# A change to a kernel

A Trainium2 kernel in raw Bass. Each change is traced through the code before it is run; then its result is given, and at the end why.

## The inputs

From the reference program:

~~~python
kernel_name = 'mk_decoder_postln_d2_seqx_r8_5334b3'
~~~

The reference program's inputs, by name, type and shape:

~~~text
x: float32 [16, 128, 256]
ctx_2048: float32 [16, 128, 256]
L0_attn_W: float32 [512, 256]
L0_attn_b: float32 [512]
L0_xattn_ssm_kernel: float32 [16, 256]
L0_xattn_D: float32 [16]
L0_ffn_select_weight: float32 [8, 256, 8]
L0_ffn_select_mean_diff: float32 [8, 256]
L0_ffn_imp_center: float32 [8]
L0_ffn_imp_slope: float32 [8]
L0_ffn_lora_update: float32 [8, 256, 8]
L0_ffn_lora_degen: float32 [8, 256, 8]
L0_ffn_bias_w: float32 [8, 256]
L0_ffn_debias_w: float32 [8, 256]
L1_attn_Wq: float32 [256, 256]
L1_attn_Wk: float32 [64, 256]
L1_attn_Wv: float32 [64, 256]
L1_attn_Wo: float32 [256, 256]
L1_xattn_ln_w: float32 [256]
L1_xattn_ln_b: float32 [256]
L1_xattn_wq: float32 [2048, 256]
L1_xattn_wq_scale: float32 []
L1_xattn_q_in_scale: float32 [256]
L1_xattn_wqx: float32 [2048, 256]
L1_xattn_wqx_scale: float32 []
L1_xattn_qx_in_scale: float32 [256]
L1_xattn_wk: float32 [1024, 256]
L1_xattn_wk_scale: float32 []
L1_xattn_k_in_scale: float32 [256]
L1_xattn_wv: float32 [1024, 256]
L1_xattn_wv_scale: float32 []
L1_xattn_v_in_scale: float32 [256]
L1_xattn_w_kv_x: float32 [2048, 256]
L1_xattn_qln_w: float32 [128]
L1_xattn_qln_b: float32 [128]
L1_xattn_kln_w: float32 [128]
L1_xattn_kln_b: float32 [128]
L1_xattn_qxln_w: float32 [128]
L1_xattn_qxln_b: float32 [128]
L1_xattn_kxln_w: float32 [128]
L1_xattn_kxln_b: float32 [128]
L1_xattn_wproj: float32 [256, 4096]
L1_xattn_proj_w_scale: float32 []
L1_xattn_proj_in_scale: float32 []
L1_xattn_proj_smooth: float32 [4096]
L1_ffn_w_gate: float32 [256, 8]
L1_ffn_w1: float32 [8, 256, 512]
L1_ffn_w3: float32 [8, 256, 512]
L1_ffn_w2: float32 [8, 512, 256]
~~~

## The kernel

This version passes the check below. Parts that the changes do not touch are left out, as marked.

~~~python
# ... lines 1 to 3 stand in the diff
from contextlib import ExitStack
F32, F32R, BF16 = mybir.dt.float32, mybir.dt.float32r, mybir.dt.bfloat16
I32, U16 = mybir.dt.int32, mybir.dt.uint16
ACT = mybir.ActivationFunctionType
ALU = mybir.AluOpType
AX = mybir.AxisListType
B, S, C = 16, 128, 256
P = 128
CB = C // P
TOK = B * S
W512 = 512
NTG = TOK // W512
LN_EPS = 1e-5
WARM_UP = 8
CH, CD = 16, 8
NE0, NS0 = 8, 8
SEL, UPD = NE0 * NS0, NE0 * NS0
FW = SEL + UPD + NE0
HQ, HKV, HD = 16, 4, 16
G, D = 8, 128
UW = 4 * D
PAIRS = G // 2
PIECES = 2 * CB
FP8_MAX = 448.0
FP8_MIN_NORMAL = 2.0 ** -6
ROUND = 1.5 * 2.0 ** 20
E, I = 8, 512
IB = I // P
SOFTCAP = 30.0
PIECE = 2
UP_PIECES = 2 * E // PIECE
ROWS = 32
WARM_UNITS, WARM_PRODUCTS, WARM_AT_END, BY_PE = 4, 7, 10, (0, 2, 3, 7)
# ... lines 37 to 39 left out
for _name, _n in (("ab", 4), ("qw", 1), ("qb", 1), ("kw", 1), ("kb", 1), ("qxw", 1), ("qxb", 1),
                  ("kxw", 1), ("kxb", 1), ("lnw", 2), ("lnb", 2), ("sq", 2), ("sk", 2), ("sv", 2),
# ... lines 42 to 46 left out
class Links:
    def __init__(self, eng, sem):
        self.eng, self.sem, self.base, self.n, self.i, self.per = eng, sem, 0, 0, None, 0
# ... lines 50 to 54 left out
    def __call__(self, ins):
        ins.then_inc(self.sem, 1)
        self.n += 1
        at = self.base + self.n
        self.eng.wait_ge(self.sem, at if self.i is None else self.i * self.per + at)
        return ins
class Unit:
    def __init__(self, b, g, per, peeled, b_par, turn):
        self.b, self.g, self.n, self.peeled, self.b_par, self.turn = b, g, b * per + g, peeled, b_par, turn
    def before(self, k):
        return not self.peeled or self.n >= k
def skewed(eng, outer, per, stages, peel=1):
    def step(b, g, i=None, j=0):
        for stage, lag in stages:
            at, back = (g - lag) % per, -((g - lag) // per)
            if i is not None:
                stage(Unit(i * peel + (j - back), at, per, False, (j - back) % 2, i + (j - back) // 2))
            elif 0 <= b - back < outer:
                stage(Unit(b - back, at, per, True, (b - back) % 2, (b - back) // 2))
    loops = outer // peel - 1
    for b in range(peel):
        for g in range(per):
            step(b, g)
    if loops:
        with eng.Fori(1, loops + 1) as i:
            for j in range(peel):
                for g in range(per):
                    step(None, g, i, j)
    for b in range(peel * (loops + 1), outer):
        for g in range(per):
            step(b, g)
    for g in range(max(lag for _, lag in stages)):
        step(outer + g // per, g % per)
def build(nc, io, stop=99):
    ctx = ExitStack()
    with ctx:
        held = []
        def sem(name):
            held.append(nc.alloc_semaphore(name=name))
            return held[-1]
        def layer(f, *a, **k):
            f(*a, **k, **args)
            nc.clear_and_free_semaphores(list(held))
# ... lines 98 to 101 left out
        X = sbuf(ctx, "X", [P, B, C], F32)
        XT = sbuf(ctx, "XT", [P, CB, TOK], F32)
# ... lines 104 to 106 left out
        ps = [ctx.enter_context(nc.psum_tensor(f"ps{i}", [P, W512], F32)) for i in range(8)]
        def col(name, k=0):
            a = SMALL[name][0] + k
            return small[:, a:a + 1]
# ... lines 111 to 116 left out
        args = dict(nc=nc, io=io, sem=sem, sbuf=sbuf, X=X, XT=XT, small=small, ident=ident, ps=ps,
                    col=col, cols=cols)
# ... lines 119 to 149 left out
def norm_layer(tag, nc, io, sem, sbuf, X, XT, small, ident, ps, col, cols, from_channels=False,
# ... lines 151 to 153 left out
    HB = B // 2
    with ctx:
        st = stats if stats is not None else sbuf(ctx, tag + "_st", [P, B, 6], F32)
        total, diff, var, rstd, shift, power = (sbuf(ctx, f"{tag}_m{k}", [P, B], F32) for k in range(6))
# ... lines 158 to 173 left out
        with nc.Block() as block:
            if through:
                @block.sync
                def _(sp):
                    halves = [slice(half * HB, half * HB + HB) for half in range(2)]
                    for half, h in enumerate(halves):
                        sp.dma_start(X[:, h, :], through[0][half * HB * P:(half + 1) * HB * P, :].rearrange(
                            "(b p) c -> p b c", p=P)).then_inc(d_in[half], 16)
                    for half, h in enumerate(halves):
                        sp.wait_ge(s_norm, half * BY_DVE + BY_DVE)
                        sp.wait_ge(s_norma, half * 2 + 2)
# ... lines 185 to 191 left out
            def _(pe):
# ... lines 193 to 202 left out
                if back:
                    for tg in range(NTG):
                        half, odd = tg // 2, tg % 2
                        pe.wait_ge(s_norm, half * BY_DVE + (BY_DVE if odd else 4))
                        if odd:
                            pe.wait_ge(s_norma, half * 2 + 2)
# ... lines 209 to 215 left out
            def _(act):
                if early is not None:
                    early.pack(act)
                def evacuate(tg):
                    for k in range(CB):
                        act.wait_ge(s_back, tg * 2 + k + 1)
                        out, bank = XT[:, k, tg * W512:(tg + 1) * W512], ps[tg * 2 + k][:, :]
                        if affine:
                            ins = act.activation(out, bank, ACT.Identity, bias=col(affine[1], k), scale=col(affine[0], k))
                        else:
                            ins = act.activation(out, bank, ACT.Copy)
                        ins.then_inc(s_free, 1)
                for half in range(2):
                    act.wait_ge(s_shift, half + 1)
                    for b in range(half * HB + BY_DVE, half * HB + HB):
                        act.activation(dst[:, b, :], tile(b), ACT.Identity, bias=shift[:, b:b + 1],
                                       scale=rstd[:, b:b + 1]).then_inc(s_norma, 1)
# ... lines 233 to 239 left out
            def _(pool):
                pool.memset(power[:, :], -0.5).then_inc(s_cst, 1)
                pool.wait_ge(s_cst, 1)
                for half in range(2):
                    h = slice(half * HB, half * HB + HB)
                    pool.wait_ge(s_var, half + 1)
                    pool.tensor_tensor(rstd[:, h], var[:, h], power[:, h], ALU.pow).then_inc(s_rstd, 1)
# ... lines 247 to 249 left out
            def _(dve):
                link = Links(dve, s_link)
                def statistics(half):
                    if through:
                        dve.wait_ge(d_in[half], 16)
                    if stats is None:
                        for b in range(half * HB, half * HB + HB):
                            if from_channels and b % 2 == 0:
                                dve.wait_ge(s_tok, b // 2 + 1)
                            ins = dve.bn_stats(st[:, b, :], tile(b))
# ... lines 260 to 268 left out
                def scaling(half):
                    h = slice(half * HB, half * HB + HB)
                    dve.wait_ge(s_rstd, half + 1)
                    dve.scalar_tensor_tensor(shift[:, h], total[:, h], -0.5, rstd[:, h], ALU.mult, ALU.mult
                                             ).then_inc(s_shift, 1)
                    dve.wait_ge(s_shift, half + 1)
# ... lines 275 to 282 left out
def scan_layer(ct, d_ct, nc, io, sem, sbuf, X, XT, small, ident, ps, col, cols):
    ctx = ExitStack()
    with ctx:
# ... lines 286 to 291 left out
        s_id, s_mm, s_act, s_zero, s_scan, s_add = (sem("a_" + n) for n in
                                                    ("id", "mm", "act", "zero", "scan", "add"))
        with nc.Block() as block:
# ... lines 295 to 304 left out
            def _(pe):
                pe.wait_ge(d_w, 32)
                for tg in range(NTG):
# ... lines 308 to 310 left out
                    for m in range(4):
# ... lines 312 to 314 left out
                        mm.then_inc(s_mm, 1)
            @block.scalar
            def _(act):
                for tg in range(NTG):
                    if tg >= 2:
                        act.wait_ge(s_scan, 2 * (tg - 1))
                    for m in range(4):
                        act.wait_ge(s_mm, 4 * tg + m + 1)
                        out = (gate if m < CB else val)[:, tg % 2, m % CB, :]
                        act.activation(out, ps[(tg % 2) * 4 + m][:, :], ACT.Sigmoid if m < CB else ACT.Tanh,
                                       bias=col("ab", m)).then_inc(s_act, 1)
# ... lines 326 to 350 left out
def conv_layer(ct, d_c, nc, io, sem, sbuf, X, XT, small, ident, ps, col, cols):
    ctx = ExitStack()
    with ctx:
# ... lines 354 to 359 left out
        s_rev, s_tz, s_kv, s_mm, s_prod, s_red, s_add = (sem("b_" + n) for n in
                                                        ("rev", "tz", "kv", "mm", "prod", "red", "add"))
        d_raw, d_centred = [sem(f"b_raw{w}") for w in range(2 * PAIRS)], sem("b_centred")
        s_sum, s_mean, s_shift, s_fold = (sem("b_" + n) for n in ("sum", "mean", "shift", "fold"))
        HB = B // 2
# ... lines 365 to 367 left out
        def head(u):
            return u.b * 4 + u.g // 2
        with nc.Block() as block:
            @block.sync
            def _(sp):
                def load(u):
                    if u.g % 2 == 0:
                        if u.before(8):
                            sp.wait_ge(s_mm, u.n - 6)
# ... lines 377 to 383 left out
            def _(pool):
# ... lines 385 to 389 left out
                def products(u):
                    if u.before(2):
                        pool.wait_ge(s_mm, u.n - 1)
                    half = (u.g % 2) * HB
                    for k in range(CB):
                        c = ct_v[:, k, half:half + HB, bass.ds(head(u) * CD, CD)]
                        ins = pool.tensor_tensor(kv[:, u.g % 2, k, :].rearrange("p (b j i) -> p b j i", j=CD, i=CD),
                                                 c.unsqueeze(3).to_broadcast([P, HB, CD, CD]),
                                                 c.unsqueeze(2).to_broadcast([P, HB, CD, CD]), ALU.mult)
                    ins.then_inc(s_kv, 1)
                skewed(pool, CH // 4, 8, [(products, 0)])
            @block.tensor
            def _(pe):
                def conv(u):
                    pe.wait_ge(s_kv, u.n + 1)
                    if u.g % 2 == 0:
                        pe.wait_ge(s_tz, head(u) + 1)
# ... lines 407 to 411 left out
                    pe.matmul(hi[:, :], t[:, 0:P], kv[:, u.g % 2, 1, :], start=False, stop=True).then_inc(s_mm, 1)
                skewed(pe, CH // 4, 8, [(conv, 0)])
            @block.vector
            def _(dve):
# ... lines 416 to 422 left out
                def queries(u):
                    dve.wait_ge(s_mm, u.n + 1)
                    half = (u.g % 2) * HB
# ... lines 426 to 432 left out
                    for k in range(CB):
                        dve.wait_ge(s_prod, 2 * u.n + 1 + k)
                        o = res_v[:, k, half:half + HB, bass.ds(head(u) * CD, CD)]
                        dve.tensor_reduce(o, prod[:, k, :].rearrange("p (b j i) -> p b j i", j=CD, i=CD),
                                          AX.X, ALU.add).then_inc(s_red, 1)
                skewed(dve, CH // 4, 8, [(diagonal, 0), (queries, 3)])
                dve.wait_ge(s_red, 4 * CH)
                dve.tensor_tensor(XT[:, :, :], XT[:, :, :], res[:, :, :], ALU.add).then_inc(s_add, 1)
                dve.wait_ge(s_add, 1)
def routed_layer(nc, io, sem, sbuf, X, XT, small, ident, ps, col, cols):
    ctx = ExitStack()
    with ctx:
# ... lines 445 to 458 left out
        mx = sbuf(ctx, "mx", [P, B], F32)
# ... lines 460 to 466 left out
        s_one, s_pr, s_cm, s_cst, s_mm, s_u, s_z, s_ex, s_mk, s_t, s_te, s_o, s_x, s_link = (
            sem("c_" + n) for n in ("one", "pr", "cm", "cst", "mm", "u", "z", "ex", "mk", "t", "te", "o", "x", "link"))
        def over(a, n):
            return a.unsqueeze(2).to_broadcast([P, B, n])
        with nc.Block() as block:
# ... lines 472 to 482 left out
            def _(pool):
                pool.memset(ones[:, :], 1.0)
                for n in range(NE0):
                    ins = pool.memset(prio[:, n:n + 1], float(NE0 - n))
                ins.then_inc(s_one, 1)
                pool.memset(pad[:, :], 0.0).then_inc(s_pad, 1)
            @block.tensor
            def _(pe):
# ... lines 491 to 497 left out
                for b in range(B):
                    for k in range(CB):
                        mm = pe.matmul(ps[b // 2][:, (b % 2) * C:(b % 2) * C + FW], XT[:, k, b * S:(b + 1) * S],
                                       wf[:, k, :], start=(k == 0), stop=(k == CB - 1))
                    if b % 2:
                        mm.then_inc(s_mm, 1)
# ... lines 504 to 508 left out
                for b in range(B):
                    pe.wait_ge(s_te, b // 4 + 1)
                    if b >= 8 and b % 2 == 0:
                        pe.wait_ge(s_x, b - 6)
                    mm = pe.matmul(ps[4 + (b // 2) % 4][:, (b % 2) * C:(b % 2 + 1) * C], mkt[:, b, :], lw[:, :],
                                   start=True, stop=True)
                    if b % 2:
                        mm.then_inc(s_o, 1)
            @block.scalar
            def _(act):
                for b in range(B):
                    ins = act.activation(sq[:, b, :], X[:, b, :], ACT.Square, accum_out=xx[:, b:b + 1])
                ins.then_inc(s_sq, 1)
                act.wait_ge(s_z, 1)
                act.activation(gt[:, :, :], sc[:, :, :], ACT.Exp, scale=-1.0).then_inc(s_ex, 1)
# ... lines 524 to 528 left out
            def _(dve):
# ... lines 530 to 543 left out
                for q in range(B // 2):
                    dve.wait_ge(s_mm, q + 1)
# ... lines 546 to 548 left out
                    ins = dve.tensor_copy(xm[:, 2 * q:2 * q + 2, :], bank[:, :, SEL + UPD:FW])
                link(ins)
# ... lines 551 to 553 left out
                link(dve.tensor_reduce(sc[:, :, :], s2.rearrange("p b (n s) -> p b n s", s=NS0), AX.X, ALU.add))
# ... lines 555 to 557 left out
                link(dve.reciprocal(xm[:, :, :], xm[:, :, :]))
# ... lines 559 to 564 left out
                dve.wait_ge(s_ex, 1)
                link(dve.tensor_scalar(gt[:, :, :], gt[:, :, :], 1.0, None, ALU.add))
                link(dve.reciprocal(gt[:, :, :], gt[:, :, :]))
                link(dve.tensor_reduce(mx[:, :], gt[:, :, :], AX.X, ALU.max))
                link(dve.tensor_tensor(eq[:, :, :], gt[:, :, :], over(mx[:, :], NE0), ALU.is_ge))
                link(dve.tensor_tensor(eq[:, :, :], eq[:, :, :],
                                       prio[:, :].unsqueeze(1).to_broadcast([P, B, NE0]), ALU.mult))
                link(dve.tensor_reduce(pm[:, :], eq[:, :, :], AX.X, ALU.max))
                link(dve.tensor_tensor(eq[:, :, :], eq[:, :, :], over(pm[:, :], NE0), ALU.is_equal))
                link(dve.tensor_scalar(keep[:, :], mx[:, :], -1.0, 2.0, ALU.mult, ALU.add))
                link(dve.tensor_tensor(mk[:, :, UPD:UPD + NE0], eq[:, :, :], over(mx[:, :], NE0), ALU.mult))
                for h in range(2):
                    bs = slice(h * 8, h * 8 + 8)
                    ins = dve.tensor_tensor(mk[:, bs, 0:UPD].rearrange("p b (n s) -> p b n s", s=NS0),
                                            u_[:, bs, SEL:SEL + UPD].rearrange("p b (n s) -> p b n s", s=NS0),
                                            mk[:, bs, UPD:UPD + NE0].unsqueeze(3).to_broadcast([P, 8, NE0, NS0]), ALU.mult)
                ins.then_inc(s_mk, 1)
                for b in range(B):
                    dve.wait_ge(s_o, b // 2 + 1)
                    dve.scalar_tensor_tensor(X[:, b, :], X[:, b, :], keep[:, b:b + 1],
                                             ps[4 + (b // 2) % 4][:, (b % 2) * C:(b % 2 + 1) * C],
                                             ALU.mult, ALU.add).then_inc(s_x, 1)
                dve.wait_ge(s_x, B)
class CausalWeights:
    def __init__(self, ctx, sbuf, nc):
        self.wq = sbuf(ctx, "d_wq", [P, CB, C], F32)
        self.wk = sbuf(ctx, "d_wk", [P, CB, P], F32)
        self.wv = sbuf(ctx, "d_wv", [P, CB, HKV * HD], F32)
        self.wo = sbuf(ctx, "d_wo", [P, 2, C], F32)
        self.wide_q = sbuf(ctx, "wide_q", [P, CB, HQ // HKV * P], F32)
        self.wide_k = sbuf(ctx, "wide_k", [P, CB, P], F32)
        self.identb = sbuf(ctx, "identb", [P, P], BF16)
        self.mask = sbuf(ctx, "mask", [P, HQ // HKV, P], BF16)
# ... lines 598 to 600 left out
        self.LOADS = 16 * (3 + HKV)
    def load(self, sp, io):
        for name, dst in (("d_wq", self.wide_q), ("d_wk", self.wide_k), ("d_wv", self.wv)):
            sp.dma_start(dst[:, :, :], io[name].rearrange("(k p) n -> p k n", p=P)).then_inc(self.loaded, 16)
        for h in range(HKV):
            sp.dma_start(self.wo[h * 32:(h + 1) * 32, :, :],
                         io["d_wo"][h * 64:(h + 1) * 64, :].rearrange("(t r) n -> r t n", r=32)).then_inc(self.loaded, 16)
    def pack(self, act):
        act.wait_ge(self.loaded, self.LOADS)
        for k in range(CB):
            for r in range(2):
                wide = self.wide_q[:, k, :].rearrange("p (t r h s) -> p r t h s", t=2, r=2, h=HKV)[:, r, :, :, 0:HD]
                act.activation(self.wq[:, k, :].rearrange("p (t h r d) -> p r t h d", t=2, h=HKV, r=2)[:, r, :, :, :],
                               wide, ACT.Copy).then_inc(self.packed, 1)
        for r in range(2):
            act.activation(self.wk[:, :, :].rearrange("p k (h r d) -> p r k h d", h=HKV, r=2)[:, r, :, :, :],
                           self.wide_k[:, :, :].rearrange("p k (h s) -> p k h s", h=HKV)[:, :, :, 0:HD],
                           ACT.Copy).then_inc(self.packed, 1)
    def fill(self, pool):
        pool.memset(self.v[:, :, :, :], 0.0).then_inc(self.zeroed, 1)
        pool.memset(self.mask[:, :, :], 0.0).then_inc(self.zeroed, 1)
        pool.memset(self.identb[:, :], 0.0).then_inc(self.zeroed, 1)
        pool.wait_ge(self.zeroed, 3)
        pool.affine_select(out=self.mask[:, :, :], in_=self.mask[:, :, :], compare_op=ALU.is_ge, fill=-1e30,
                           base=0, pattern=[[0, HQ // HKV], [-1, P]], channel_multiplier=1).then_inc(self.filled, 1)
        pool.affine_select(out=self.identb[:, :], in_=self.identb[:, :], compare_op=ALU.not_equal, fill=1.0,
                           base=0, pattern=[[-1, P]], channel_multiplier=1).then_inc(self.filled, 1)
class Batch:
    def __init__(self, b):
        self.b, self.n, self.par = b, b, b % 2
def causal_layer(held_weights, row_stats, quant, nc, io, sem, sbuf, X, XT, small, ident, ps, col, cols):
    ctx = ExitStack()
    with ctx:
        QB = HQ // HKV
        ROWS = P // HKV
        own = held_weights
        identb, mask, v = own.identb, own.mask, own.v
        side = sbuf(ctx, "side", [P, 2, HKV], F32)
        side1 = sbuf(ctx, "side1", [P, 2], F32)
        qt = sbuf(ctx, "qt_", [P, 2, 2, P], F32)
        kd = sbuf(ctx, "kd", [P, 2, 2, P], F32)
        neg = sbuf(ctx, "neg", [P, 2, HKV, QB], F32)
        pr = sbuf(ctx, "d_pr", [P, 2, HKV, QB, P], F32)
        tot = sbuf(ctx, "d_tot", [P, 2, HKV, QB], F32)
        rec = sbuf(ctx, "rec", [P, 2, HKV, QB], F32)
# ... lines 646 to 665 stand in the diff
        def head(u, h):
            return HKV * u.b + h + 1
        def batches(stages):
            for step in range(B + max(lag for _, lag in stages)):
                for stage, lag in stages:
                    if 0 <= step - lag < B:
                        stage(Batch(step - lag))
        with nc.Block() as block:
            @block.sync
            def _(sp):
                weights.load(sp, 0)
                weights.load_rows(sp, 0)
            @block.gpsimd
            def _(pool):
                def normalise(h):
                    def stage(u):
                        pool.wait_ge(s_rc, head(u, h))
                        pool.tensor_tensor(pr[:, u.par, h, :, :], pr[:, u.par, h, :, :],
                                           rec[:, u.par, h, :].unsqueeze(2).to_broadcast([P, QB, P]), ALU.mult
                                           ).then_inc(s_pn, 1)
                    return stage
                def low(u):
                    i = u.b - 4
                    if 0 <= i < PIECES:
                        weights.low(pool, 0, i)
                    elif PIECES <= i < PIECES + 2:
                        weights.rows_low(pool, 0, i - PIECES)
                def deviations(u):
                    pool.wait_ge(s_mean, u.b + 1)
                    r, q, variance = first[:, u.b:u.b + 1], second[:, u.b:u.b + 1], mean_var[:, u.b, 1:2]
                    pool.tensor_scalar(r, variance, LN_EPS, None, ALU.add).then_inc(s_step, 1)
                    pool.wait_ge(s_step, 4 * u.b + 1)
                    pool.tensor_tensor(r, r, power[:, :], ALU.pow).then_inc(s_first, 1)
                    pool.wait_ge(s_first, u.b + 1)
                    pool.tensor_tensor(q, variance, r, ALU.mult).then_inc(s_step, 1)
                    pool.wait_ge(s_step, 4 * u.b + 2)
                    pool.tensor_tensor(q, q, r, ALU.mult).then_inc(s_step, 1)
                    pool.wait_ge(s_step, 4 * u.b + 3)
                    pool.tensor_scalar(q, q, LN_EPS, None, ALU.add).then_inc(s_step, 1)
                    pool.wait_ge(s_step, 4 * u.b + 4)
                    pool.tensor_tensor(q, q, power[:, :], ALU.pow).then_inc(s_second, 1)
                pool.memset(power[:, :], -0.5).then_inc(s_power, 1)
                pool.wait_ge(s_power, 1)
                batches([(deviations, 4), (low, 1)] + [(normalise(h), 2) for h in range(HKV)])
            @block.tensor
            def _(pe):
# ... lines 712 to 714 left out
                def project(u):
                    x = XT[:, :, u.b * S:(u.b + 1) * S]
                    if u.b >= 1:
                        pe.wait_ge(s_q, u.b)
                        pe.wait_ge(s_k, u.b)
                        pe.wait_ge(s_v, u.b)
                    for t in range(2):
                        for k in range(CB):
                            pe.matmul(bP[:, t * P:(t + 1) * P], own.wq[:, k, t * P:(t + 1) * P], x[:, k, :],
                                      start=(k == 0), stop=(k == CB - 1))
                    for k in range(CB):
                        pe.matmul(bP[:, KEYS:KEYS + P], own.wk[:, k, :], x[:, k, :], start=(k == 0), stop=(k == CB - 1))
                    for k in range(CB):
                        mm = pe.matmul(bP[:, VALUES:VALUES + HKV * HD], x[:, k, :], own.wv[:, k, :],
                                       start=(k == 0), stop=(k == CB - 1))
                    mm.then_inc(s_mm, 1)
                def masks(heads):
                    def stage(u):
                        for h in heads:
                            if u.b >= 1:
                                pe.wait_ge(s_ex, HKV * (u.b - 1) + h + 1)
                            pe.matmul(bS[h][:, :], identb[:, :], mask[:, :, :].rearrange("p t k -> p (t k)"),
                                      start=True, stop=False)
                    return stage
                def scores(u):
                    pe.wait_ge(s_q, u.b + 1)
                    pe.wait_ge(s_k, u.b + 1)
                    for t in range(2):
                        for h in range(HKV):
                            mm = pe.matmul(bS[h][:, t * C:(t + 1) * C], qt[rows(h), u.par, t, :],
                                           kd[rows(h), u.par, :, :].rearrange("p r k -> p (r k)"), start=False, stop=(t == 1))
                    mm.then_inc(s_s, 1)
                def turn(heads):
                    def stage(u):
# ... lines 749 to 756 stand in the diff
                    return stage
# ... lines 758 to 769 stand in the diff
                        for h in range(HKV):
                            mm = pe.matmul(bF[rows(h), 0:C], v[:, u.b % 3, :, :].rearrange("p r n -> p (r n)")[
                                :, r * P + h * ROWS:r * P + (h + 1) * ROWS], pt[:, h, :, r, :], start=(r == 0), stop=(r == 1))
                    mm.then_inc(s_c, 1)
                def out(u):
                    pe.wait_ge(s_cc, u.b + 1)
# ... lines 776 to 783 stand in the diff
                def values(u):
                    act.wait_ge(s_mm, u.b + 1)
                    act.wait_ge(s_q, u.b + 1)
                    if u.b >= 3:
                        act.wait_ge(s_c, u.b - 2)
                    act.activation(v[:, u.b % 3, :, 0:P].rearrange("p r (h s) -> p r h s", h=HKV)[:, :, :, 0:HD],
                                   bP[:, VALUES:VALUES + HKV * HD].rearrange("p (h d) -> p h d", h=HKV).unsqueeze(1)
# ... lines 791 to 800 stand in the diff
                def high(u):
                    i = u.b - 4
                    if 0 <= i < PIECES:
                        weights.high(act, 0, i)
                    elif PIECES <= i < PIECES + 2:
                        weights.rows_high(act, 0, i - PIECES)
                def rows_scaled(u):
                    act.wait_ge(s_normed, u.b + 1)
                    act.wait_ge(s_second, u.b + 1)
# ... lines 810 to 816 stand in the diff
                                  ).then_inc(s_side, 1)
                dve.wait_ge(s_side, 1)
                dve.tensor_reduce(side1[:, :], side[:, :, :], AX.X, ALU.add).then_inc(s_side, 1)
                quant.constants(dve, col, cols)
                dve.wait_ge(s_side, 2)
                def queries(u):
                    if u.b >= 2:
                        dve.wait_ge(s_s, u.b - 1)
                    dve.tensor_scalar(qt[:, u.par, :, :].rearrange("p t s -> p (t s)"), bP[:, 0:C], float(HD) ** -0.5, None,
                                      ALU.mult).then_inc(s_q, 1)
                def keys(u):
                    dve.wait_ge(s_mm, u.b + 1)
                    if u.b >= 2:
                        dve.wait_ge(s_s, u.b - 1)
                    dve.tensor_tensor(kd[:, u.par, :, :], bP[:, KEYS:KEYS + P].unsqueeze(1).to_broadcast([P, 2, P]),
                                      side1[:, :].unsqueeze(2).to_broadcast([P, 2, P]), ALU.mult).then_inc(s_k, 1)
# ... lines 833 to 840 stand in the diff
                        dve.wait_ge(s_ex, head(u, h))
                        if u.b >= 2:
                            dve.wait_ge(s_pn, HKV * (u.b - 2) + h + 1)
                        dve.reciprocal(rec[:, u.par, h, :], tot[:, u.par, h, :]).then_inc(s_rc, 1)
                    return stage
                def turned(h):
                    def stage(u):
                        n = turn_no[h, u.b]
                        dve.wait_ge(s_tp, n + 1)
                        if u.b >= 1:
# ... lines 851 to 863 stand in the diff
                def row_normed(u):
                    dve.wait_ge(s_first, u.b + 1)
                    dve.tensor_scalar(X[:, u.b, :], X[:, u.b, :], mean_var[:, u.b, 0:1], first[:, u.b:u.b + 1],
                                      ALU.subtract, ALU.mult).then_inc(s_normed, 1)
                def context(u):
                    dve.wait_ge(s_c, u.b + 1)
                    if u.b >= 2:
                        dve.wait_ge(s_o, u.b - 1)
                    dve.tensor_copy(cxt[:, u.par, :, :].rearrange("p t s -> p (t s)"), bF[:, 0:C]).then_inc(s_cc, 1)
                def residual(u):
                    dve.wait_ge(s_o, u.b + 1)
                    dve.tensor_tensor(X[:, u.b, :], X[:, u.b, :], bF[:, C:2 * C], ALU.add).then_inc(s_x, 1)
# ... lines 876 to 885 stand in the diff
    total = sbuf(ctx, "head_sums", [P, 2, PIECES, 4], F32)
    for w in range(2 * PAIRS):
        cross, p = divmod(w, PAIRS)
        act.dma_start(st[:, w, :, :], io["wcross" if cross else "wself"][2 * p:2 * p + 2, :, :].rearrange(
            "g (k p) n -> p (g k) n", p=P)).then_inc(d_raw[w], 16)
    for j, (si, sw) in enumerate((("sq", "wsq"), ("sk", "wsk"), ("sv", "wsv"), ("sqx", "wsqx"))):
        act.activation(fold[:, j, :], cols(si), ACT.Copy, scale=col(sw)).then_inc(s_fold, 1)
    act.wait_ge(s_fold, 4)
    heads = [(i, h) for i in range(PIECES) for h in range(4 if i < CB else 2)]
    for w in range(2 * PAIRS):
        cross = w // PAIRS
        act.wait_ge(d_raw[w], 16)
        for i, h in heads:
            x = st[:, w, i, h * D:(h + 1) * D]
            j = 1 if i >= CB else 3 if cross else 0
            scale = 1.0 if cross and i >= CB else fold[:, j, i % CB:i % CB + 1]
            act.activation(x, x, ACT.Copy, scale=scale, accum_out=total[:, w % 2, i, h:h + 1]).then_inc(s_sum, 1)
        for i in range(CB, PIECES):
            if not cross:
                x = st[:, w, i, 2 * D:UW]
                act.activation(x, x, ACT.Copy, scale=fold[:, 2, i % CB:i % CB + 1]).then_inc(s_shift, 1)
        act.wait_ge(s_sum, len(heads) * (w + 1))
        act.activation(total[:, w % 2, 0:CB, :], total[:, w % 2, 0:CB, :], ACT.Copy, scale=-1.0 / D).then_inc(s_mean, 1)
        act.activation(total[:, w % 2, CB:PIECES, 0:2], total[:, w % 2, CB:PIECES, 0:2], ACT.Copy, scale=-1.0 / D
                       ).then_inc(s_mean, 1)
        act.wait_ge(s_mean, 2 * w + 2)
        for i, h in heads:
            x = st[:, w, i, h * D:(h + 1) * D]
            act.activation(x, x, ACT.Identity, bias=total[:, w % 2, i, h:h + 1]).then_inc(s_shift, 1)
        act.wait_ge(s_shift, len(heads) * (w + 1) + CB * min(w + 1, PAIRS))
        act.dma_start(io["centred"][w, :, :, :], st[:, w, :, :]).then_inc(d_centred, 16)
    act.wait_ge(d_centred, 16 * 2 * PAIRS)
class Weights:
    def __init__(self, tag, quant, first, io, sem, sbuf, ctx):
        self.quant, self.first, self.io = quant, first, io
# ... lines 921 to 924 left out
    def count(self, w, i, pieces=PIECES):
        return (w - self.first) * pieces + i + 1
# ... lines 927 to 930 left out
    def load(self, sp, w):
        if w > self.first:
            sp.wait_ge(self.s_lo, self.count(w - 1, PIECES - 1))
        sp.dma_start(self.st[:, :, :], self.io["centred"][w, :, :, :]).then_inc(self.d_w, 16)
    def load_rows(self, sp, w):
        if w > self.first:
# ... lines 937 to 940 left out
    def high(self, act, w, i):
        act.wait_ge(self.d_w, 16 * (w - self.first) + 16)
# ... lines 943 to 947 left out
    def rows_high(self, act, w, i):
        act.wait_ge(self.d_p, 16 * (w - self.first) + 16)
# ... lines 950 to 954 left out
class Quant:
# ... lines 956 to 964 left out
    def constants(self, dve, col, cols):
        for j, si in enumerate(("sq", "sk", "sv", "sqx")):
            dve.reciprocal(self.inv[:, j, :], cols(si))
        dve.reciprocal(self.invsm[:, :], cols("smooth"))
        dve.tensor_scalar(self.pscale[:, :], col("pin"), col("pw"), None, ALU.mult)
        for h, names in enumerate((("qw", "qb", "kw", "kb"), ("qxw", "qxb", "kxw", "kxb"))):
            for j, name in enumerate(names):
                k = (float(D) ** -0.5 if j < 2 else 1.0) * (1.0 if j % 2 else float(D) ** 0.5)
                ins = dve.tensor_scalar(self.aff[:, h, j:j + 1], col(name), k, None, ALU.mult)
        return ins
def quant_layer(row_stats, quant, rows_stored, nc, io, sem, sbuf, **args):
    args = dict(nc=nc, io=io, sem=sem, sbuf=sbuf, **args)
    XT, cols, col = args["XT"], args["cols"], args["col"]
# ... lines 978 to 983 left out
def round_codes(ctx, xq, quant, nc, io, sem, sbuf, X, XT, small, ident, ps, col, cols):
# ... lines 985 to 993 left out
    s_y, s_clamp, s_power, s_magic, s_signs, s_z, s_acted, s_copied = (
        sem("e_" + n) for n in ("y", "clamp", "power", "magic", "signs", "z", "acted", "copied"))
# ... lines 996 to 999 left out
    with nc.Block() as block:
# ... lines 1001 to 1009 left out
        def _(pe):
            pe.wait_ge(s_signs, 4)
            for n in range(N):
                for q in range(TILES):
# ... lines 1014 to 1016 left out
                    elif n >= 2:
# ... lines 1018 to 1023 left out
        def _(act):
            def scaled(n):
                if n >= 3:
                    act.wait_ge(s_z, (n - 2) * TILES)
                act.activation(y[:, n % 3, :], XT[:, n % CB, :], ACT.Copy,
                               scale=quant.inv[:, n // CB, n % CB:n % CB + 1]).then_inc(s_y, 1)
# ... lines 1030 to 1039 left out
        def _(dve):
            halves = [slice(h * HALF, (h + 1) * HALF) for h in range(2)]
            def round_up(n):
# ... lines 1043 to 1045 left out
                for i, h in enumerate(halves):
                    dve.wait_ge(s_clamp, 2 * n + i + 1)
                    dve.tensor_scalar(p2[:, n % 2, h].bitcast(U16), y[:, n % 3, h].bitcast(U16), 0x7F80, None,
                                      ALU.bitwise_and).then_inc(s_power, 1)
                if n >= 2:
                    dve.wait_ge(s_z, (n - 1) * TILES)
                for i, h in enumerate(halves):
                    dve.wait_ge(s_power, 2 * n + i + 1)
# ... lines 1054 to 1069 left out
        self.slot, self.par, self.place = self.w % 2, n % 2, n % 4
# ... lines 1071 to 1073 left out
    for step in range(units + max(lag for _, lag in stages)):
        for stage, lag in stages:
            if 0 <= step - lag < units:
                stage(Pair(step - lag))
def attention(xq, row_stats, quant, rows_stored, nc, io, sem, sbuf, X, XT, small, ident, ps, col, cols):
    ctx = ExitStack()
    QW = 2 * D
    HEADS = 4
# ... lines 1082 to 1087 left out
    with ctx:
# ... lines 1089 to 1092 left out
        half = sbuf(ctx, "half", [P, 6], F32)
# ... lines 1094 to 1100 left out
        neg = sbuf(ctx, "neg_", [P, 2, HEADS], F32)
# ... lines 1102 to 1110 left out
        scale = sbuf(ctx, "row_scale", [P, B], F32)
        s_row, s_mean, s_spread, s_scale, s_normed = (sem("u_" + n) for n in ("row", "mean", "spread", "scale", "normed"))
# ... lines 1113 to 1115 left out
        (s_cst, s_chi, s_clo, s_q, s_kv, s_stat, s_var, s_rstd, s_qn, s_kvn, s_tq, s_tk, s_qt, s_kt, s_sc, s_neg,
         s_ex, s_rec, s_pn, s_tp, s_pt, s_o, s_y, s_yc, s_p2, s_m, s_t, s_z, s_w, s_x) = (sem(f"u_{n}") for n in names)
        bQ, bKV, bTQ, bTK, bS, bR, bO, bW = ps
        def columns(j, b):
            return xq[:, j, :, b * S:(b + 1) * S]
        def context(u, after):
# ... lines 1122 to 1126 left out
        with nc.Block() as block:
            @block.sync
            def _(sp):
# ... lines 1130 to 1133 left out
                def load_context(u):
# ... lines 1135 to 1139 left out
                    sp.dma_start(raw[:, b % 4, :, :], io["ctxT"].rearrange("(k p) n -> p k n", p=P)[
                        :, :, b * S:(b + 1) * S]).then_inc(d_c[b % 4], 16)
                def store_rows(u):
                    if not u.last:
                        return
                    sp.wait_ge(s_normed, u.b + 1)
                    for name in ("rows_x", "sums"):
                        sp.dma_start(io[name][u.b * S:(u.b + 1) * S, :], X[:, u.b, :]).then_inc(rows_stored, 16)
                in_steps([(load_weights, 0), (load_context, 0), (store_rows, 7)])
            @block.tensor
            def _(pe):
                pe.wait_ge(s_cst, 3)
                def queries(u):
# ... lines 1153 to 1160 left out
                    mm.then_inc(s_q, 1)
# ... lines 1162 to 1196 left out
                def scores(u):
                    pe.wait_ge(s_qt, u.n + 1)
                    pe.wait_ge(s_kt, u.n + 1)
                    if u.n >= 1:
                        pe.wait_ge(s_ex, u.n)
# ... lines 1202 to 1205 left out
                def turn_p(u):
                    pe.wait_ge(s_pn, u.n + 1)
# ... lines 1208 to 1211 left out
                    mm.then_inc(s_tp, 1)
                def values(u):
# ... lines 1214 to 1219 left out
                    mm.then_inc(s_o, 1)
                def output(u):
                    pe.wait_ge(s_z, u.n + 1)
                    if u.n >= 1:
                        pe.wait_ge(s_x, u.n)
# ... lines 1225 to 1242 left out
            def _(act):
# ... lines 1244 to 1261 left out
                def turned_q(u):
# ... lines 1263 to 1266 left out
                    act.activation(qkt[:, u.par, 0:HEADS, :], bTQ[:, :].rearrange("p (h s) -> p h s", h=HEADS),
                                   ACT.Identity, bias=a[:, 1:2], scale=a[:, 0:1]).then_inc(s_qt, 1)
                def turned_k(u):
# ... lines 1270 to 1273 left out
                    act.activation(qkt[:, u.par, HEADS:HEADS + 2, :], bTK[:, 0:2 * S].rearrange("p (h s) -> p h s", h=2),
                                   ACT.Identity, bias=a[:, 3:4], scale=a[:, 2:3]).then_inc(s_kt, 1)
                def exps(u):
# ... lines 1277 to 1279 left out
                    for h in range(HEADS):
                        ins = act.activation(pr[:, u.par, h, :], bS[:, h * S:(h + 1) * S], ACT.Exp,
                                             bias=neg[:, u.par, h:h + 1], accum_out=tot[:, u.par, h:h + 1])
# ... lines 1283 to 1288 left out
                def scaled(u):
# ... lines 1290 to 1292 left out
                    for h in range(HEADS):
                        head = HEADS * u.w + h
                        ins = act.activation(y[:, u.par, h * S:(h + 1) * S], bO[:, h * S:(h + 1) * S], ACT.Copy,
                                             scale=invsm[:, head:head + 1])
# ... lines 1297 to 1350 left out
            def _(dve):
# ... lines 1352 to 1389 left out
                def power(u):
# ... lines 1391 to 1401 left out
                def residual(u):
# ... lines 1403 to 1408 left out
                def row_moments(u):
# ... lines 1410 to 1412 left out
                def row_normed(u):
# ... lines 1414 to 1424 left out
        self.high = sbuf(ctx, "w_high", [P, 2, E, 2 * I], F32R)
# ... lines 1426 to 1440 left out
        for half in range(2):
# ... lines 1442 to 1503 left out
def moe_layer(experts, nc, io, sem, sbuf, X, XT, small, ident, ps, col, cols):
    ctx = ExitStack()
    NT = moe_tiles()
    low, high, w2 = experts.low, experts.high, experts.w2
# ... lines 1508 to 1510 left out
    with ctx:
# ... lines 1512 to 1519 left out
        lg, ex, p_, one, two, mask, pos, count, all_ones, tri, ones, past, lane = buf[:13]
        at_tile, values = buf[13:15], buf[15:17]
# ... lines 1522 to 1531 left out
        mx = sbuf(ctx, "f_mx", [P, B], F32)
# ... lines 1533 to 1538 left out
        row = sbuf(ctx, "f_row", [P, 2, B], F32)
# ... lines 1540 to 1558 left out
        fall, spread_, power, rstd, shift = (sbuf(ctx, "f_" + n, [P, B], F32) for n in ("fall", "spread", "power", "rstd", "shift"))
        s_stats, s_mean, s_fall, s_rstd, s_shift, s_by_act, s_by_dve = (sem("f_" + n) for n in (
# ... lines 1561 to 1567 left out
        turns = ps[1:5]
# ... lines 1569 to 1573 left out
        def chunks(q):
            i, e = experts.place(q)
            first = BY_PE.index(q) * PIECE * CB
            return [(first + n * CB + k, (i, e.start + n, slice(k * I, (k + 1) * I))) for n in range(PIECE) for k in range(CB)]
        with nc.Block() as block:
# ... lines 1579 to 1674 left out
            def _(act):
                act.activation(minus[:, :], ident[:, :], ACT.Copy, scale=-1.0).then_inc(s_minus, 1)
                logits = ps[6][:, :].rearrange("p (i j e) -> p j i e", i=4, e=ROWS)[:, :, :, 0:E]
                act.activation(lg[:, :, :].rearrange("p (j i) e -> p j i e", i=4), logits, ACT.Tanh,
                               scale=1.0 / SOFTCAP).then_inc(s_th, 1)
# ... lines 1680 to 1710 left out
                for q in range(QUARTERS):
                    act.wait_ge(s_shift, q + 1)
                    for b in by_act(q):
                        act.activation(X[:, b, :], X[:, b, :], ACT.Identity, bias=shift[:, b:b + 1],
                                       scale=rstd[:, b:b + 1]).then_inc(s_by_act, 1)
                act.wait_ge(s_by_act, sum(len(by_act(q)) for q in range(QUARTERS)))
            @block.gpsimd
            def _(pool):
                pool.iota(token_i[:, :], pattern=[[P, B]], base=-TOK, channel_multiplier=1).then_inc(s_token, 1)
                for n in range(E):
                    ins = pool.memset(prio[:, n:n + 1], float(E - n))
# ... lines 1722 to 1756 left out
            def _(dve):
# ... lines 1758 to 1854 left out
                def moments(q):
# ... lines 1856 to 1859 left out
                    for b in range(4 * q, 4 * q + 4):
                        ins = dve.bn_aggr(mean_var[:, b, :], stats[:, b, :])
# ... lines 1862 to 1873 left out
def _launch_arrays(i):
# ... lines 1875 to 1898 left out
    QB, PAD = HQ // HKV, P // HKV
# ... lines 1900 to 1907 left out
    side = lambda w: w.reshape(w.shape[0], -1, C)
# ... lines 1909 to 1929 left out
~~~

## The check

Each version is built for the chip and then run in the instruction-level simulator with its race detector on. The run must end, and the outputs must be finite and agree with the reference within bounds. A version can fail by a data race, a semaphore race, a deadlock, NaN or inf, wrong values, a read of memory that it has not written, or a refusal by the build. The simulator fills memory that was never written with NaN and refuses most reads of bytes that still belong to an earlier tile. The race detector takes semaphore waits and drains, with what follows from them, as order. Queue order serves between TensorE's matmuls and transposes, except in the row-tile case below; on another engine it does not order a compute instruction's write after an earlier compute instruction's read, whatever the distance. It also counts as data races, when nothing orders them, two engines on one PSUM bank and 32-partition quadrant, reads included; two matmuls from different row tiles of one tiling mode into one bank and quadrant; and two Pool instructions in which different Q7 cores both read or both write the same 16 partitions, the cores being counted from each operand's start partition. A wait on an engine's compute instruction covers its earlier compute instructions. Most reads of SBUF or PSUM bytes last written under another tensor's name are refused, padding included.

## Change 1, to the kernel above

~~~diff
--- before.py
+++ after.py
@@ -1,3 +1,4 @@
+import itertools
 import numpy as np
 import concourse.bass as bass
 from concourse import mybir
@@ -646,20 +647,26 @@
         pt = sbuf(ctx, "pt_", [P, HKV, 2, 2, P], F32)
         cxt = sbuf(ctx, "cxt", [P, 2, 2, P], F32)
         weights = Weights("sw_", quant, 0, io, sem, sbuf, ctx)
-        (s_side, s_mm, s_k, s_q, s_v, s_s, s_mx, s_ex, s_rc, s_pn, s_tp, s_cp, s_c, s_cc, s_o,
-         s_x) = (sem("d_" + n) for n in ("side", "mm", "k", "q", "v", "s", "mx", "ex", "rc", "pn",
+        (s_side, s_mm, s_k, s_q, s_v, s_s, s_half, s_mx, s_ex, s_rc, s_pn, s_tp, s_cp, s_c, s_cc, s_o,
+         s_x) = (sem("d_" + n) for n in ("side", "mm", "k", "q", "v", "s", "half", "mx", "ex", "rc", "pn",
                                          "tp", "cp", "c", "cc", "o", "x"))
         mean_var = sbuf(ctx, "d_mean_var", [P, B, 2], F32)
         first, second = (sbuf(ctx, "d_" + n, [P, B], F32) for n in ("first", "second"))
         power = sbuf(ctx, "d_power", [P, 1], F32)
         lnx = sbuf(ctx, "d_lnx", [P, 2, C], F32)
-        s_row, s_mean, s_power, s_step, s_first, s_second, s_normed, s_lnx = (sem("d_" + n) for n in (
-            "row", "mean", "power", "step", "first", "second", "normed", "lnx"))
+        s_row, s_mean, s_power, s_step, s_first, s_second, s_normed, s_lnx, s_rowed = (sem("d_" + n) for n in (
+            "row", "mean", "power", "step", "first", "second", "normed", "lnx", "rowed"))
         bP, bS, bT, bF = ps[0], ps[1:5], ps[5:7], ps[7]
         ROW = HKV
-        turns = [(h, step - lag) for step in range(B + 6) for h, lag in ((2, 3), (3, 3), (ROW, 6), (0, 2), (1, 2))
+        turns = [(h, step - lag) for step in range(B + 6) for h, lag in ((1, 3), (2, 3), (3, 3), (ROW, 6), (0, 2))
                  if 0 <= step - lag < B]
         turn_no = {turn: i for i, turn in enumerate(turns)}
+        copies = list(itertools.accumulate(h != ROW for h, _ in turns))
+        def bank_left(eng, n):
+            if n >= 2 and turns[n - 2][0] == ROW:
+                eng.wait_ge(s_rowed, turns[n - 2][1] + 1)
+            elif n >= 2:
+                eng.wait_ge(s_cp, copies[n - 2])
         KEYS, VALUES = C, C + P
         def rows(h):
             return slice(h * ROWS, (h + 1) * ROWS)
@@ -749,8 +756,7 @@
                         for h in heads:
                             n = turn_no[h, u.b]
                             pe.wait_ge(s_pn, head(u, h))
-                            if n >= 2:
-                                pe.wait_ge(s_cp, n - 1)
+                            bank_left(pe, n)
                             for t in range(QB):
                                 mm = pe.transpose(bT[n % 2][:, t * P:(t + 1) * P], pr[:, u.par, h, t, :], ident[:, :])
                             mm.then_inc(s_tp, 1)
@@ -758,12 +764,12 @@
                 def turn_row(u):
                     n = turn_no[ROW, u.b]
                     pe.wait_ge(s_lnx, u.b + 1)
-                    pe.wait_ge(s_cp, n - 1)
+                    bank_left(pe, n)
                     for k in range(CB):
                         mm = pe.transpose(bT[n % 2][:, k * P:(k + 1) * P], lnx[:, u.par, k * P:(k + 1) * P], ident[:, :])
                     mm.then_inc(s_tp, 1)
                 def context(u):
-                    pe.wait_ge(s_cp, turn_no[HKV - 1, u.b] + 1)
+                    pe.wait_ge(s_cp, copies[turn_no[HKV - 1, u.b]])
                     if u.b >= 1:
                         pe.wait_ge(s_x, u.b)
                     for r in range(2):
@@ -776,8 +782,8 @@
                     for t in range(2):
                         mm = pe.matmul(bF[:, C:2 * C], cxt[:, u.par, t, :], own.wo[:, t, :], start=(t == 0), stop=(t == 1))
                     mm.then_inc(s_o, 1)
-                batches([(scores, 2), (turn((2, 3)), 3), (project, 0), (turn_row, 6), (context, 3), (turn((0,)), 2), (masks((0, 1)), 1), (out, 3),
-                         (masks((2,)), 1), (turn((1,)), 2), (masks((3,)), 1)])
+                batches([(scores, 2), (turn((1, 2, 3)), 3), (project, 0), (turn_row, 6), (context, 3), (turn((0,)), 2), (masks((0, 1)), 1),
+                         (out, 3), (masks((2, 3)), 1)])
             @block.scalar
             def _(act):
                 act.wait_ge(own.zeroed, 3)
@@ -791,10 +797,15 @@
                                    .to_broadcast([P, 2, HKV, HD]), ACT.Copy).then_inc(s_v, 1)
                 def exps(u):
                     for h in range(HKV):
-                        act.wait_ge(s_mx, head(u, h))
+                        if h:
+                            act.wait_ge(s_mx, head(u, h))
+                        else:
+                            act.wait_ge(s_half, u.b + 1)
                         if u.b >= 2:
                             act.wait_ge(s_tp, turn_no[h, u.b - 2] + 1)
                         for t in range(QB):
+                            if h == 0 and t == QB // 2:
+                                act.wait_ge(s_mx, head(u, h))
                             ins = act.activation(pr[:, u.par, h, t, :], bS[h][:, t * P:(t + 1) * P], ACT.Exp,
                                                  bias=neg[:, u.par, h, t:t + 1], accum_out=tot[:, u.par, h, t:t + 1])
                         ins.then_inc(s_ex, 1)
@@ -810,7 +821,15 @@
                     if u.b >= 2:
                         act.wait_ge(s_tp, turn_no[ROW, u.b - 2] + 1)
                     act.activation(lnx[:, u.par, :], X[:, u.b, :], ACT.Copy, scale=second[:, u.b:u.b + 1]).then_inc(s_lnx, 1)
-                batches([(values, 1), (rows_scaled, 5), (high, 1), (exps, 2)])
+                def turned_row(u):
+                    n = turn_no[ROW, u.b]
+                    act.wait_ge(s_tp, n + 1)
+                    for k in range(CB):
+                        ins = act.activation(XT[:, k, u.b * S:(u.b + 1) * S], bT[n % 2][:, k * P:(k + 1) * P], ACT.Identity,
+                                             bias=col("lnb", k), scale=col("lnw", k))
+                    ins.then_inc(s_rowed, 1)
+                batches([(values, 1), (turned_row, 7), (rows_scaled, 5), (high, 1), (exps, 2)])
+                act.wait_ge(s_rowed, B)
             @block.vector
             def _(dve):
                 dve.tensor_reduce(side[:, :, :], ident[:, :].rearrange("p (h r d) -> p r h d", h=HKV, r=2), AX.X, ALU.add
@@ -833,8 +852,13 @@
                 def maximum(h):
                     def stage(u):
                         dve.wait_ge(s_s, u.b + 1)
-                        dve.tensor_reduce(neg[:, u.par, h, :], bS[h][:, :].rearrange("p (t k) -> p t k", t=QB),
-                                          AX.X, ALU.max, negate=True).then_inc(s_mx, 1)
+                        first = QB // 2 if h == 0 else 0
+                        score = bS[h][:, :].rearrange("p (t k) -> p t k", t=QB)
+                        if first:
+                            dve.tensor_reduce(neg[:, u.par, h, 0:first], score[:, 0:first, :], AX.X, ALU.max, negate=True
+                                              ).then_inc(s_half, 1)
+                        dve.tensor_reduce(neg[:, u.par, h, first:QB], score[:, first:QB, :], AX.X, ALU.max, negate=True
+                                          ).then_inc(s_mx, 1)
                     return stage
                 def reciprocal(h):
                     def stage(u):
@@ -851,13 +875,6 @@
                             dve.wait_ge(s_c, u.b)
                         dve.tensor_copy(pt[:, h, :, :, :].rearrange("p t r s -> p (t r s)"), bT[n % 2][:, :]).then_inc(s_cp, 1)
                     return stage
-                def turned_row(u):
-                    n = turn_no[ROW, u.b]
-                    dve.wait_ge(s_tp, n + 1)
-                    for k in range(CB):
-                        ins = dve.tensor_scalar(XT[:, k, u.b * S:(u.b + 1) * S], bT[n % 2][:, k * P:(k + 1) * P],
-                                                col("lnw", k), col("lnb", k), ALU.mult, ALU.add)
-                    ins.then_inc(s_cp, 1)
                 def row_moments(u):
                     dve.wait_ge(s_row, u.b + 1)
                     dve.bn_aggr(mean_var[:, u.b, :], row_stats[:, u.b, :]).then_inc(s_mean, 1)
@@ -876,10 +893,10 @@
                 def statistics(u):
                     dve.wait_ge(s_x, u.b + 1)
                     dve.bn_stats(row_stats[:, u.b, :], X[:, u.b, :]).then_inc(s_row, 1)
-                batches([(row_moments, 4), (row_normed, 5), (maximum(0), 2), (turned(2), 3), (maximum(1), 2), (turned(3), 3), (maximum(2), 2), (reciprocal(0), 2),
-                         (maximum(3), 2), (keys, 0), (queries, 0), (turned_row, 6), (reciprocal(1), 2), (context, 3), (turned(0), 2), (reciprocal(2), 2),
-                         (residual, 3), (statistics, 3), (turned(1), 2), (reciprocal(3), 2)])
-                dve.wait_ge(s_cp, len(turns))
+                batches([(row_moments, 4), (row_normed, 5), (maximum(0), 2), (turned(1), 3), (maximum(1), 2), (turned(2), 3), (maximum(2), 2), (reciprocal(0), 2),
+                         (turned(3), 3), (maximum(3), 2), (keys, 0), (queries, 0), (reciprocal(1), 2), (context, 3), (turned(0), 2),
+                         (reciprocal(2), 2), (residual, 3), (statistics, 3), (reciprocal(3), 2)])
+                dve.wait_ge(s_cp, copies[-1])
 def centre_weights(ctx, act, d_raw, d_centred, s_sum, s_mean, s_shift, s_fold, io, sbuf, col, cols):
     st = sbuf(ctx, "raw_weights", [P, 2 * PAIRS, PIECES, UW], F32)
     fold = sbuf(ctx, "fold", [P, 4, CB], F32)
~~~

### Trace

**Step 1. The hunks in order.**
- `itertools` is imported.
- `s_half` and `s_rowed` are added. `turns` becomes (1,3), (2,3), (3,3), (ROW,6), (0,2). `copies` and `bank_left` are new.
- PE `turn`: the wait on `s_cp` becomes `bank_left(pe, n)`, which guards `bT` = `ps[5:7]`.
- PE `turn_row` uses `bank_left`, and `context` waits on `copies[...]`.
- PE stage order: heads 1, 2, 3 are turned at lag 3, head 0 at lag 2; masks are regrouped.
- ACT `exps`: head 0 starts on `s_half` and waits on `s_mx` only at t == 2. It touches `bS[0]` = `ps[1]`, `neg`, `tot` and `pr`.
- ACT `turned_row` is new at lag 7. It reads `bT`, writes `XT` and increments `s_rowed`; a tail wait is added.
- DVE `maximum(0)` is split into two reduces with `s_half` and `s_mx`.
- DVE `turned_row` is removed, the stages are reordered, and the tail wait becomes `copies[-1]`.

**Step 2. Do the three turn orders agree?**
In step s, PE issues heads 1, 2, 3 of batch s-3, then the row of s-6, then head 0 of s-2. That is the order of `turns`. DVE issues `turned(1)`, `turned(2)`, `turned(3)` at lag 3 and `turned(0)` at lag 2, which is the same order without the row.

First trips: step 2 gives (0, b0), n=0. Step 3 gives (1,0), (2,0), (3,0), (0,1), so n=1..4. `copies` is 1, 2, 3, 4, 5 there.

In step 6, n runs on from 13 as heads 1, 2, 3 of batch 3 (n=13, 14, 15), row 0 (n=16) and head 0 of batch 4 (n=17). `copies[15]`=16, `copies[16]`=16, `copies[17]`=17. The next head 1 is n=18 and its n-2 is 16, a ROW, so it waits `s_rowed` >= 1. Turn n=19 waits `s_cp` >= `copies[17]` = 17. Each count names the copy that empties the bank being rewritten, so the `bT` reuse is ordered.

**Step 3. Can the moved row evacuation deadlock?**
PE turn n=18 stands in step 7 and needs ACT `turned_row(0)`, also step 7, placed after `values(6)` and before `exps(5)`. `values(6)` needs `s_mm` >= 7 and `s_q` >= 7, both from step 6. `turned_row(0)` needs `s_tp` >= 17, from PE step 6. Nothing there depends on PE turn 18.

Head 0 at n=17 waits for copy 16, which is DVE `turned(3)` of the same step, ahead of `turned(0)`. That copy needs head 3 turned, and its `s_pn` comes from the previous step. No cycle appears.

In the drain, row 15 is turned at PE step 21 and evacuated at ACT step 22. Both `s_rowed` 16 and `copies[-1]` = 64 are reached.

**Step 4. `context` on PE.**
It reads all four heads of `pt` for batch u. Head 0 was copied a step earlier and head 3 is last. `copies[turn_no[3, u]]` counts every copy through head 3; for u=0 it is 4, the copies of heads 0, 1, 2, 3. The closing line is `pe.wait_ge(s_cp, copies[turn_no[HKV - 1, u.b]])`.

**Step 5. Operands of `turned_row` on ACT.**
It reads fp32 PSUM, writes fp32 SBUF, and takes [P, 1] bias and scale from `small`. `scale*x + bias` with `lnw` and `lnb` is the old multiply and add. ScalarE may read PSUM. The `XT` slice of batch u was last read by `project(u)`, whose `s_mm` ACT waited for in `values(u)`, seven steps earlier in ACT order. That closes the write after read.

**Step 6. The split maximum: values.**
`QB` = 4, so `first` = 2. The first reduce covers columns 0:256 of `bS[0]` and writes `neg[..., 0:2]`. The second covers 256:512 and writes `neg[..., 2:4]`. ACT reads `neg` 0 and 1 after `s_half` >= u+1, and `neg` 2 and 3 after `s_mx`, count 4u+1. As byte ranges these are matched. The local name `first` shadows the SBUF tensor only inside that stage, which does not use the tensor. Rewriting `neg` two batches later is covered: `scores(u)` follows `masks(u)`, which waited for the exps of batch u-1.

**Step 7. The split maximum: the bank.**
Is `bS[0]` held by two engines at once? `bS[0]` is `ps[1]`, [P, 512] fp32, exactly one 2 KiB bank over all four quadrants. DVE for batch 0 issues:
- reduce A: reads `score[:, 0:2, :]`, `.then_inc(s_half, 1)`
- reduce B: reads `score[:, 2:4, :]`, `.then_inc(s_mx, 1)`

ACT for batch 0, h=0:
- `act.wait_ge(s_half, u.b + 1)`, satisfied at 1 when A completes
- t=0: activation reading `bS[0][:, 0:128]`
- t=1: activation reading `bS[0][:, 128:256]`
- only at t=2: `act.wait_ge(s_mx, 1)`.

Between A's completion and B's completion, ACT's t=0 and t=1 reads and DVE's reduce B work on one bank. DVE has no wait between A and B, so B does not wait for ACT. ACT's t=0 does not wait for B, because `s_mx` comes later. For u >= 2 the extra wait is `s_tp` of batch u-2, which says nothing about B.

The Trainium skill's PSUM page says that ScalarE reading against VectorE reading one bank and quadrant collides even at disjoint columns, and asks for guarding by bank × quadrant. The check counts reads too. Before the change `act.wait_ge(s_mx, head(u, h))` stood ahead of t=0 and closed this pair. It now leaves t=0 and t=1 uncovered in all sixteen batches.

**Step 8. Could some other wait order the pair?**
ACT's earlier stages in the step are `values`, `turned_row`, `rows_scaled` and `high`. `values(u+1)` waits on the projection and `s_q` of batch u+1, made by DVE in step u+1, before `maximum(0)` of batch u in step u+2. `turned_row` waits on `s_tp`. `rows_scaled` waits on `s_normed` and `s_second`, and `row_normed` stands before `maximum(0)` in its DVE step. None reaches reduce B.

**Step 9. Remaining places.**
Heads 1 to 3 keep a whole reduce and the full `s_mx` wait: `first` is 0, so `s_half` is touched by head 0 only. `masks` waits on `s_ex`, which follows t=3, so PE against ACT is ordered. `tot` and `pr` reuse keeps `s_tp`, now on the new numbering, with each turn earlier in PE order. SBUF does not grow.

**Step 10. Weighing.**
Turn numbering, bank reuse and the moved row copy hold. The unordered ACT and DVE reads of `ps[1]` begin with the first batch and exist on every schedule, since no semaphore separates them. The forecast is a data race reported as a PSUM bank conflict between the t=0 or t=1 exponential of head 0 and the second reduce of `maximum(0)`.

Verdict before the run: it fails with a data race (chance of passing: 3 in 100).

### Result

The version failed with a data race.

~~~text
PsumBankConflict: PSUM bank conflict (core 0): Activation READ(ps1) and the earlier DVE READ(ps1) both use PSUM bank 1, partitions 0-31, and nothing orders them: the earlier instruction is DVE instruction #357 and engine Activation is only synchronized with DVE instructions through #356.
Prior Instruction I-4267 : DVE TensorReduce out=[dt.float32@neg_set+2:[[32, 128], [1, 2]]] in=[dt.float32@ps1_set+256:[[512, 128], [128, 2], [1, 128]]] op=AluOpType.max axis=AxisListType.X negate=True  update:S[d_mx]++1
Current Instruction I-3670 : ACT Activation wait:S[d_half]>=1 out=[dt.float32@d_pr_set:[[4096, 128], [1, 128]], dt.float32@d_tot_set:[[32, 128], [1, 1]]] in=[dt.float32@ps1_set:[[512, 128], [1, 128]], dt.float32@neg_set:[[32, 128], [1, 1]], 1, 0] func=ActivationFunctionType.Exp 
~~~

## Trying a fix

Step 7 of the trace found this fault. DVE #357 is reduce B, reading `ps1` from +256 and updating `d_mx`. The Activation's wait `d_half`>=1 covers DVE only through #356, reduce A. A repair must finish both reads of the bank before t=0; no split within one bank allows the overlap.

~~~diff
--- before.py
+++ after.py
@@ -648,6 +648,6 @@
         cxt = sbuf(ctx, "cxt", [P, 2, 2, P], F32)
         weights = Weights("sw_", quant, 0, io, sem, sbuf, ctx)
-        (s_side, s_mm, s_k, s_q, s_v, s_s, s_half, s_mx, s_ex, s_rc, s_pn, s_tp, s_cp, s_c, s_cc, s_o,
-         s_x) = (sem("d_" + n) for n in ("side", "mm", "k", "q", "v", "s", "half", "mx", "ex", "rc", "pn",
+        (s_side, s_mm, s_k, s_q, s_v, s_s, s_mx, s_ex, s_rc, s_pn, s_tp, s_cp, s_c, s_cc, s_o,
+         s_x) = (sem("d_" + n) for n in ("side", "mm", "k", "q", "v", "s", "mx", "ex", "rc", "pn",
                                          "tp", "cp", "c", "cc", "o", "x"))
         mean_var = sbuf(ctx, "d_mean_var", [P, B, 2], F32)
@@ -798,13 +798,8 @@
                 def exps(u):
                     for h in range(HKV):
-                        if h:
-                            act.wait_ge(s_mx, head(u, h))
-                        else:
-                            act.wait_ge(s_half, u.b + 1)
+                        act.wait_ge(s_mx, head(u, h))
                         if u.b >= 2:
                             act.wait_ge(s_tp, turn_no[h, u.b - 2] + 1)
                         for t in range(QB):
-                            if h == 0 and t == QB // 2:
-                                act.wait_ge(s_mx, head(u, h))
                             ins = act.activation(pr[:, u.par, h, t, :], bS[h][:, t * P:(t + 1) * P], ACT.Exp,
                                                  bias=neg[:, u.par, h, t:t + 1], accum_out=tot[:, u.par, h, t:t + 1])
@@ -853,11 +848,6 @@
                     def stage(u):
                         dve.wait_ge(s_s, u.b + 1)
-                        first = QB // 2 if h == 0 else 0
-                        score = bS[h][:, :].rearrange("p (t k) -> p t k", t=QB)
-                        if first:
-                            dve.tensor_reduce(neg[:, u.par, h, 0:first], score[:, 0:first, :], AX.X, ALU.max, negate=True
-                                              ).then_inc(s_half, 1)
-                        dve.tensor_reduce(neg[:, u.par, h, first:QB], score[:, first:QB, :], AX.X, ALU.max, negate=True
-                                          ).then_inc(s_mx, 1)
+                        dve.tensor_reduce(neg[:, u.par, h, :], bS[h][:, :].rearrange("p (t k) -> p t k", t=QB),
+                                          AX.X, ALU.max, negate=True).then_inc(s_mx, 1)
                     return stage
                 def reciprocal(h):
~~~

One reduce now reads all of `bS[0]`, and all four exponentials follow its `s_mx`, whose count stays 4u+1. No DVE read of that bank remains beside them. The new turn order and the ACT row evacuation stay as they were; their `s_cp` and `s_rowed` counts recount correctly and no cycle appears. The remaining risk is a second fault in those parts that the early stop hid, which seems small. Chance of passing: 90 in 100.

The patched version passed the check.

The run confirms that one reduce behind `s_mx` clears the conflict, and it shows no second fault behind the early stop that this check finds; the patched version was not run on a chip. The patch cures the fault. It gives up head 0's early start and keeps the new turn order and ACT's `turned_row`. "no split within one bank allows the overlap" is too broad: accesses to separate 32-partition quadrants of one bank may overlap in time. "A repair must finish both reads of the bank before t=0" is too strict as well: reduce B could instead wait for ACT's t=1, with t=2 still waiting for reduce B. Heads 1 to 3 needed no mending.

## Why change 1 failed

The deciding rule is in the check and on the Trainium skill's PSUM page: two engines on one bank and 32-partition quadrant must be ordered, reads included. Before the change, the `s_mx` wait ahead of t=0 followed the whole reduce. A chip would be harmed wherever the reads overlap: the page measured ScalarE-read against VectorE-read as raising `PSUM_COLLISION`, with mostly wrong data for colliding readers.

The trace in hindsight. The forecast was right, and by the real cause. Step 7 decided it, and step 8 rightly found no other wait that covers the pair.

Step 5 is false in one count, "seven steps earlier in ACT order". `values` has lag 1 and `turned_row` lag 7, so `s_mm` was awaited six steps earlier. The order it argues still holds.

The numbers of steps 2 to 4 recount correctly: n=16 for row 0, `copies[15]` = 16, and 64 copies in all. The patched version keeps the new turn numbering, `bank_left` and ACT's `turned_row`, and its pass agrees with the order that steps 2 to 5 argue, as far as the simulator's check goes.

To carry over. When a producer's work on one PSUM bank is split so that another engine can start on the finished half, check the wait against every remaining access to that bank and quadrant, reads at disjoint columns included, and not only against the bytes consumed.
